# A change to a kernel

A Trainium2 kernel in raw Bass. Each change is traced through the code before it is run; then its result is given, and at the end why.

## The inputs

The reference program's inputs, by name, type and shape:

~~~text
L0_attn_x: float32 [8, 1024, 256]
L0_attn_Wq: float32 [16, 256, 16]
L0_attn_Wk: float32 [16, 256, 16]
L0_attn_Wv: float32 [16, 256, 16]
L0_ffn_Wg: float32 [256, 1024]
L0_ffn_bg: float32 [1024]
L0_ffn_Wu: float32 [256, 1024]
L0_ffn_bu: float32 [1024]
L0_ffn_Wd: float32 [1024, 256]
L0_ffn_bd: float32 [256]
L0_ffn_Wq: float32 [256, 512]
L0_ffn_keys: float32 [4, 64, 2, 64]
L0_ffn_down_embed: float32 [1024, 256]
L0_ffn_up_embed: float32 [1024, 256]
L1_attn_wq: float32 [128, 256]
L1_attn_wk: float32 [128, 256]
L1_attn_wv: float32 [128, 256]
L1_attn_wo: float32 [256, 128]
L1_ffn_Wm: float32 [256, 256]
L1_ffn_bm: float32 [256]
L1_ffn_expert_emb: float32 [32, 16]
L1_ffn_W1: float32 [16, 32, 128]
L1_ffn_b1: float32 [16, 128]
L1_ffn_W2: float32 [16, 128, 32]
L1_ffn_b2: float32 [16, 32]
L1_ffn_Wo: float32 [256, 256]
L1_ffn_bo: float32 [256]
~~~

## The kernel

This version passes the check below. Parts that the changes do not touch are left out, as marked.

~~~python
from contextlib import ExitStack
import numpy as np
import concourse.bass as bass
from concourse import mybir
F32 = mybir.dt.float32
BF16 = mybir.dt.bfloat16
F32R = mybir.dt.float32r
ALU = mybir.AluOpType
ACT = mybir.ActivationFunctionType
AX = mybir.AxisListType
P = 128
D = 256
DC = D // P
T = 1024
KT = T // P
BANK = 512
EPS = 1e-5
FAR = -1e30
def wait(engine, sem, value):
    if not isinstance(value, int) or value > 0:
        engine.wait_ge(sem, value)
# ... lines 22 to 42 left out
def ln_scales(nc, STATS, MEAN, RS, tag, loads=None, consts=None):
    with ExitStack() as ctx:
# ... lines 45 to 47 left out
        with nc.Block() as block:
# ... lines 49 to 57 left out
            def _(dve):
# ... lines 59 to 66 left out
                nc.vector.scalar_tensor_tensor(out=VE, in0=DM, scalar=0.25, in1=VE,
                                               op0=ALU.mult, op1=ALU.add).then_inc(var_ready, 1)
# ... lines 69 to 83 left out
def causal_attention(nc, x, X, STATS, MEAN, RS, B, Wq, Wk, Wv, ident, identb):
    H, HS = Wq.shape[0], Wq.shape[2]
    HH = H // 2
    G = 4
    PARTS_Q = (0, 0, 1, 1, 0, 2)
    PARTS_K = (0, 1, 0, 1, 2, 0)
    K6 = len(PARTS_Q) * HS
    K9 = K6 + 3
    SCALE = 1.0 / float(np.sqrt(D))
    MAXU = sorted(((h, n, qt, kc) for qt in range(KT) for kc in range(qt // 4 + 1)
                   for n in (min(2, BANK // min(BANK, (qt + 1) * P - kc * BANK)),) for h in range(0, G, n)),
                  key=lambda u: (u[0] + u[1], u))
    SCORES = [(g, kt, j, c) for g in range(2) for kt in range(KT) for j in range(G) for c in range(kt // 4, 2)]
    def back_pieces():
        out = []
# ... lines 99 to 113 stand in the diff
            head = VALUES + (projections(third_hf) if third_hf is not None else [])
# ... lines 115 to 122 stand in the diff
                    done += columns[at]
                    at += 1
                after[min(at, len(BACK) - 1)].append(u)
                spent += c
        after[OUT_AT].append(("o", 0))
        after[-1].append(("o", 1))
        return after
    NPT = 8
    with ExitStack() as ctx:
        def sb(name, shape, dt=F32):
            return ctx.enter_context(nc.sbuf_tensor(name, shape, dt))
        def sem(name):
            return ctx.enter_context(nc.semaphore(name))
        wq = sb("wq_sb", [P, DC, H, HS])
        wk = sb("wk_sb", [P, DC, H, HS])
        wv = sb("wv_sb", [P, DC, H, HS])
# ... lines 139 to 141 left out
        V = sb("values", [P, 2, KT, HH, 32])
        QS = sb("q_stack", [P, 2, HH, T], BF16)
        KS = sb("k_stack", [P, 2, HH, T], BF16)
        PT = sb("probsT", [P, NPT, T])
        REM = sb("split_rest", [P, BANK])
        PC = sb("split_parts", [P, 2, 3, BANK], BF16)
        M2 = sb("maxima", [P, HH, KT, 2])
        NM = sb("row_max", [P, 2, G * KT])
# ... lines 150 to 152 left out
        RZ = sb("recip_sum", [P, 4, G])
        XN = OS[:, 0:2 * D].rearrange("p (s d) -> p s d", s=2)
        ON = REM[:, 0:4 * G * HS].rearrange("p (t j d) -> p t j d", t=4, j=G)
        F = [ctx.enter_context(nc.psum_tensor(f"front{i}", [P, BANK], F32)) for i in range(3)]
        ST = [ctx.enter_context(nc.psum_tensor(f"scoresT{i}", [P, BANK], F32)) for i in range(3)]
        PV = ctx.enter_context(nc.psum_tensor("pv", [P, 2 * BANK], F32))
# ... lines 159 to 161 left out
        consts_ready = sem("consts_ready")
# ... lines 163 to 191 left out
        def consts(pool):
            nc.gpsimd.memset(maskq[:, :], 0.0).then_inc(masks_zeroed, 1)
            nc.gpsimd.memset(maskk[:, :], 0.0).then_inc(masks_zeroed, 1)
            nc.gpsimd.memset(V[:, :, :, :, HS:32], 0.0).then_inc(masks_zeroed, 1)
            pool.wait_ge(masks_zeroed, 3)
            nc.gpsimd.memset(KS[K6:K9, :, :, :], 1.0).then_inc(consts_ready, 1)
            pool.wait_ge(consts_ready, 1)
            nc.gpsimd.affine_select(out=maskq[:, :], in_=maskq[:, :], compare_op=ALU.is_ge, fill=FAR,
                                    base=0, pattern=[[-1, P]], channel_multiplier=1).then_inc(consts_ready, 1)
            nc.gpsimd.affine_select(out=maskk[:, :], in_=maskk[:, :], compare_op=ALU.is_ge, fill=FAR,
                                    base=0, pattern=[[1, P]], channel_multiplier=-1).then_inc(consts_ready, 1)
            nc.gpsimd.memset(V[:, :, :, :, HS:HS + 1], 1.0).then_inc(consts_ready, 1)
# ... lines 204 to 249 left out
        def _(pe):
            pe.sem_inc(pv_done, 2)
            pe.wait_ge(weights_in, 16 * 3 * DC)
            pe.wait_ge(consts_ready, 4)
            def fill(unit, base, k, b, hf):
# ... lines 255 to 260 left out
                elif unit == ("p", 0) and hf == 0:
                    pe.wait_ge(front_free, AHEAD + base + k + 3)
# ... lines 263 to 266 left out
                pe.wait_ge(front_free, AHEAD + base + k + 1)
# ... lines 268 to 298 left out
            def turn_out(b, base, k, hf, g):
                pe.wait_ge(out_ready, 4 * b + 2 * hf + g + 2)
                for c in range(2):
                    pe.wait_ge(front_free, AHEAD + base + k + 1)
# ... lines 303 to 308 left out
            def scores(b, hf, g, kt, j):
                h = G * g + j
                if kt == 0 and j == 0:
                    pe.wait_ge(maxrows_in[g], 16 * (2 * b + hf + 1))
                for c in range(kt // 4, 2):
                    i = SCORES.index((g, kt, j, c)) + hf * len(SCORES)
                    pe.wait_ge(probs_ready, SPB * b + i + 1)
                    bank = ST[i % 3]
                    q0 = max(kt * P, c * BANK)
                    at = q0 - c * BANK
                    diag = c == kt // 4
                    mm = nc.tensor.matmul(bank[:, at:BANK], KS[0:K9, hf, h, kt * P:(kt + 1) * P],
                                          QS[0:K9, hf, h, q0:(c + 1) * BANK], start=True, stop=not diag)
# ... lines 322 to 338 stand in the diff
                    if piece[0] == "s":
                        scores(b, hf, *piece[1:])
                    else:
                        values(b, hf, *piece[1:])
                    for unit in after:
                        k = fill(unit, base, k, *((b, hf) if unit[0] == "o" else third if unit[0] in "xp" else following))
                return k
            k0 = 0
            for unit in projections(0) + VALUES:
                k0 = fill(unit, 0, k0, 0, 0)
            for unit in projections(1):
                k0 = fill(unit, 0, k0, 0, 1)
            for unit in MAXIMA:
                k0 = fill(unit, 0, k0, 0, 0)
            if B > 1:
                with pe.Fori(0, B - 1) as b:
# ... lines 355 to 360 left out
        def _(act):
            act.sem_inc(probs_ready, 3)
            act.sem_inc(out_ready, 1)
            with act.Fori(0, B) as b:
                for i, (g, kt, j, c) in enumerate(SCORES + SCORES):
# ... lines 366 to 370 left out
                    q0 = max(kt * P, c * BANK)
# ... lines 372 to 377 left out
                    nc.scalar.activation(OS[:, :], PV[:, :], ACT.Copy).then_inc(out_ready, 1)
        @block.vector
        def _(dve):
            dve.sem_inc(front_free, AHEAD + 3)
            dve.sem_inc(outs_added, 1)
            nc.vector.memset(M2[:, :, :, :], -3e38)
            def norm(b, t):
                nc.vector.tensor_scalar(XN[:, t % 2, :], X[:, KT * b + t, :], MEAN[:, bass.ds(KT * b + t, 1)],
                                        RS[:, bass.ds(KT * b + t, 1)], ALU.subtract, ALU.mult).then_inc(xn_ready, 1)
            def empty(unit, base, k, b, hf):
# ... lines 388 to 397 left out
                dve.wait_ge(front_done, base + k + 1)
# ... lines 399 to 407 left out
                elif kind == "p":
                    u = unit[1]
                    pc = PC[:, u % 2, :, :]
                    wait(dve, parts_stored[u % 2], 16 * (2 * n + u // 2))
                    nc.vector.tensor_copy(pc[:, 0, :], bank[:, :])
                    dve.drain()
                    nc.vector.tensor_tensor(REM[:, :], bank[:, :], pc[:, 0, :], ALU.subtract).then_inc(front_free, 1)
# ... lines 415 to 417 left out
                    nc.vector.tensor_tensor(pc[:, 2, :], REM[:, :], pc[:, 1, :], ALU.subtract).then_inc(parts_ready, 1)
                elif kind == "m":
# ... lines 420 to 422 left out
                    nc.vector.tensor_reduce(M2[:, hs, qt, kc], bank[:, 0:heads * w].rearrange("p (h k) -> p h k", h=heads),
                                            AX.X, ALU.max).then_inc(front_free, 1)
# ... lines 425 to 429 left out
                elif kind == "t":
                    wait(dve, maxp_stored, 16 * (2 * n + unit[1]))
# ... lines 432 to 434 left out
                    nc.vector.scalar_tensor_tensor(out=MREM[:, :], in0=turned, scalar=-1.0, in1=MP[:, 0, :],
                                                   op0=ALU.mult, op1=ALU.subtract).then_inc(front_free, 1)
# ... lines 437 to 439 left out
                    nc.vector.tensor_tensor(MP[:, 2, :], MREM[:, :], MP[:, 1, :], ALU.subtract).then_inc(maxp_ready, 1)
                return k + 1
            def add_out(b, base, k, hf, g):
                for c in range(2):
                    dve.wait_ge(front_done, base + k + 1)
# ... lines 445 to 447 left out
                    nc.vector.tensor_tensor(ON, o[:, :, :, 0:HS], RZ[:, :, :].unsqueeze(3).to_broadcast([P, 4, G, HS]),
                                            ALU.mult).then_inc(front_free, 1)
# ... lines 450 to 452 left out
                    add = nc.vector.tensor_tensor(xs, xs, ON.rearrange("p t j d -> p t (j d)"), ALU.add)
                    k += 1
                add.then_inc(outs_added, 1)
# ... lines 456 to 478 left out
def expert_weights(nc, WQ, KY, DN, loaded, MT, DT, WQT, KB, ident):
    NK, _, H, KD = KY.shape
    NB = DN.shape[1]
    with ExitStack() as ctx:
# ... lines 483 to 485 left out
        zeroed = ctx.enter_context(nc.semaphore("prep_zeroed"))
        PAIRS = [(p, r) for p in range(2) for r in range(H // 2)]
        with nc.Block() as block:
            @block.tensor
            def _(pe):
                pe.wait_ge(loaded, 16 * (DC + 3))
                n = 0
                for s, r in PAIRS:
                    wait(pe, copied, n - 1)
# ... lines 495 to 499 left out
                for s, r in PAIRS:
                    wait(pe, copied, n - 1)
# ... lines 502 to 505 left out
                for c in range(DC):
                    wait(pe, copied, n)
# ... lines 508 to 512 left out
                for b in range(NB):
                    wait(pe, copied, n - 1)
# ... lines 515 to 542 left out
def expert_ffn(nc, X, STATS, MEAN, RS, B, Wg, bg, Wu, bu, Wd, bd, Wq, keys, down, up, ident):
    H, NK, _, KD = keys.shape
    NE = down.shape[0]
# ... lines 546 to 549 left out
    TT = 4
    TM = TT * P
    NM = B * KT // TT
    TOPK = 8
    with ExitStack() as ctx:
        def sb(name, shape, dt=F32):
            return ctx.enter_context(nc.sbuf_tensor(name, shape, dt))
        def sem(name):
            return ctx.enter_context(nc.semaphore(name))
# ... lines 559 to 571 left out
        E = sb("pair_exp", [P, 2, NE])
        S = sb("expert_weight", [P, TT, NE])
        SD = sb("silu_down", [P, NB, TM])
        GS = sb("silu_gate", [P, 2, TM])
# ... lines 576 to 582 left out
        RZ = sb("recip_z", [P, H])
# ... lines 584 to 592 left out
        def loads(sp):
# ... lines 594 to 599 left out
            for dst, src in moves:
                sp.dma_start(dst, src).then_inc(weights_in, 16)
# ... lines 602 to 613 left out
        F = [ctx.enter_context(nc.psum_tensor(f"front0_{i}", [P, BANK], F32)) for i in range(2)]
# ... lines 615 to 724 left out
        def _(pool):
            pool.wait_ge(weights_in, ALL_IN)
            with pool.Fori(0, NM) as m:
                pool.wait_ge(xn_ready, TT * (m + 1))
                xs = X[:, bass.ds(TT * m, TT), :]
                nc.gpsimd.tensor_tensor(xs, xs, bdr[:, :].unsqueeze(1).to_broadcast([P, TT, D]), ALU.add).then_inc(biased, 1)
                for t in range(TT):
                    pool.wait_ge(front_free, 2 * TT * m + TT + t + 3)
                    for h in range(H):
                        pool.wait_ge(a_free, H * TT * m + H * t + h + 1)
                        nc.gpsimd.tensor_tensor(A[:, h, :].rearrange("p (i j) -> p i j", i=NR),
                                                SM[:, t, 0, h, 0:NR].unsqueeze(2).to_broadcast([P, NR, NK]),
                                                SM[:, t, 1, h, :].unsqueeze(1).to_broadcast([P, NR, NK]),
                                                ALU.add).then_inc(a_ready, 1)
        @block.scalar
        def _(act):
            act.wait_ge(weights_in, ALL_IN)
            act.sem_inc(front_free, 2)
            act.sem_inc(dg_free, 2)
# ... lines 744 to 789 left out
        def _(dve):
            dve.wait_ge(weights_in, ALL_IN)
            dve.sem_inc(h_done, 2)
            dve.sem_inc(a_free, H)
            dve.sem_inc(e_free, 2)
            dve.sem_inc(w_ready, 1)
            dve.sem_inc(out_free, 2)
# ... lines 797 to 801 left out
            def tops(m, t):
                dve.wait_ge(front_free, 2 * TT * m + TT + t + 3)
                dve.sem_inc(tiles_begun, 1)
# ... lines 805 to 818 left out
                dve.sem_inc(t8_ready, 1)
# ... lines 820 to 825 left out
            def choose(m, t, h):
                top = T8[:, t % 2, :, :]
                dve.wait_ge(e_ready, H * (TT * m + t) + h + 1)
                nc.vector.scalar_tensor_tensor(out=E[:, h % 2, :], in0=A[:, h, :], scalar=top[:, h, TOPK - 1:TOPK],
                                               in1=E[:, h % 2, :], op0=ALU.is_ge, op1=ALU.mult).then_inc(a_free, 1)
                dve.drain()
                if h == 0:
                    nc.vector.tensor_scalar(S[:, t, :], E[:, 0, :], RZ[:, 0:1], None, ALU.mult).then_inc(e_free, 1)
# ... lines 834 to 843 left out
                nc.vector.tensor_tensor(S[:, t, NE - 1:NE], S[:, t, NE - 1:NE], SUM[:, :], ALU.add).then_inc(s_ready, 1)
            def hidden(m, f):
                dve.wait_ge(u_done, FB * m + f + 1)
                dve.wait_ge(dg_free, (NB + FB) * m + NB + f + 3)
                nc.vector.scalar_tensor_tensor(out=HT[:, f, :], in0=UB[f % 2][:, :], scalar=buc[:, f:f + 1],
                                               in1=GS[:, f % 2, :], op0=ALU.add, op1=ALU.mult).then_inc(h_done, 1)
            def weigh(m, t):
                tok = slice(t * P, (t + 1) * P)
                dve.wait_ge(st_done, TT * m + t + 1)
                nc.vector.tensor_tensor(SD[:, :, tok], SP[:, :, :], SD[:, :, tok], ALU.mult).then_inc(w_ready, 1)
            def add(m, t):
# ... lines 855 to 905 left out
def rotary_attention(nc, X, STATS, MEAN, RS, B, Wq, Wk, Wv, Wo, cos_d, sin_d, ident):
    HD = Wq.shape[0]
# ... lines 908 to 913 left out
    with ExitStack() as ctx:
        def sb(name, shape, dt=F32):
            return ctx.enter_context(nc.sbuf_tensor(name, shape, dt))
        def sem(name):
            return ctx.enter_context(nc.semaphore(name))
        RAW = sb("w_raw", [P, 4, D])
        WT = sb("w_turned", [P, 5, DC, HD])
        WOT = sb("woT", [HD, D])
# ... lines 922 to 929 left out
        V = sb("values1", [P, 2, KT, HD])
        PQ = sb("probs", [P, 2, T])
        PT = sb("probsT1", [P, 2, KT, P])
# ... lines 933 to 936 left out
        RZ = sb("recip_sum1", [P, 4])
        F = [ctx.enter_context(nc.psum_tensor(f"front1_{i}", [P, BANK], F32)) for i in range(2)]
        SC = ctx.enter_context(nc.psum_tensor("scores1", [P, T], F32))
        TP = ctx.enter_context(nc.psum_tensor("turned1", [P, KT, P], F32))
        OP = ctx.enter_context(nc.psum_tensor("pv1", [P, BANK], F32))
# ... lines 942 to 956 left out
        def loads(sp):
            for i, w in enumerate((Wq, Wk, Wv)):
                sp.dma_start(RAW[0:HD, i, :], w).then_inc(weights_in, 16)
# ... lines 960 to 966 left out
        def _(pe):
            pe.sem_inc(turned_done, 2)
            pe.sem_inc(pv_done, 2)
            pe.sem_inc(out_done, 2)
# ... lines 971 to 977 left out
            def fill(b, u):
# ... lines 979 to 1045 left out
        def _(act):
            act.sem_inc(exp_done, 1)
            act.sem_inc(turned_act, 1)
            act.sem_inc(ot_ready, 1)
            with act.Fori(0, B) as b:
                for t in range(KT + 1):
# ... lines 1052 to 1062 left out
                    if t >= 1:
                        act.wait_ge(pv_done, n + 2)
                        act.wait_ge(out_done, n)
                        nc.scalar.activation(OT[:, (t - 1) % 2, :], OP[:, 0:P], ACT.Copy).then_inc(ot_ready, 1)
        @block.vector
        def _(dve):
            dve.sem_inc(front_free, 2)
            dve.sem_inc(turned_dve, 1)
            dve.sem_inc(x_added, 1)
            dve.wait_ge(weights_in, 16 * 6)
            half = HD // 2
            for i in range(4):
                dve.wait_ge(front_done, i + 1)
                if i < 2:
                    src = F[i % 2][:, 0:D].rearrange("p (c h two) -> p c h two", c=DC, two=2)
# ... lines 1078 to 1080 left out
                    nc.vector.tensor_copy(WT[:, 2 * i + 1, :, half:HD], src[:, :, :, 0]).then_inc(front_free, 1)
                else:
                    dst = WT[:, 4, :, :] if i == 2 else WOT[:, :].rearrange("p (c h) -> p c h", c=2)
                    nc.vector.tensor_copy(dst, F[i % 2][:, 0:D].rearrange("p (c h) -> p c h", c=DC)).then_inc(front_free, 1)
            def norm(b, t):
                nc.vector.tensor_scalar(XN[:, t, :], X[:, KT * b + t, :], MEAN[:, bass.ds(KT * b + t, 1)],
                                        RS[:, bass.ds(KT * b + t, 1)], ALU.subtract, ALU.mult).then_inc(xn_ready, 1)
            def empty(b, par, u):
# ... lines 1089 to 1099 left out
                else:
                    _, side, q, swapped = UNITS[u]
                    tok = slice(q * BANK, (q + 1) * BANK)
                    if not swapped:
                        nc.vector.tensor_tensor(RC[:, :], bank[:, :], COS[:, tok], ALU.mult).then_inc(front_free, 1)
# ... lines 1105 to 1110 left out
            def tiles(b, par, last):
                for t in range(KT + 2):
# ... lines 1113 to 1117 left out
                    if t < KT:
# ... lines 1119 to 1122 left out
                        nc.vector.tensor_scalar(NB[:, t % 2:t % 2 + 1], MX[:, t % 2, 0:1], MX[:, t % 2, 1:2], -SCALE,
                                                ALU.max, ALU.mult).then_inc(max_ready, 1)
# ... lines 1125 to 1140 left out
                    if not last:
                        for u in UNITS_AT[t]:
                            empty(b + 1, 1 - par, u)
# ... lines 1144 to 1147 left out
            if B > 2:
                with dve.Fori(0, B // 2 - 1) as i:
                    tiles(2 * i, 0, False)
                    tiles(2 * i + 1, 1, False)
            tiles(B - 2, 0, False)
            tiles(B - 1, 1, True)
def mixture_ffn(nc, X, STATS, MEAN, RS, B, Wm, bm, emb, W1, b1, W2, b2, Wo, bo, out, ident):
    HD, E = emb.shape
    I = W1.shape[2]
    G = P // HD
    HC = D // P
    H = G * HC
    TT = 4
# ... lines 1161 to 1166 stand in the diff
        def sem(name):
            return ctx.enter_context(nc.semaphore(name))
        wm = sb("wm_sb", [P, DC, D])
        wo = sb("wo_sb", [P, HC, D])
        w1 = sb("w1_sb", [P, E, I])
        w1s = sb("w1_stack", [P, E, I], F32R)
        w2 = sb("w2_sb", [I, E, HD])
        embd = sb("emb_diag", [P, G, E])
        bmc = sb("bm_col", [P, HC])
# ... lines 1176 to 1191 stand in the diff
        MK = sb("gate_mask", [P, TT, H, E])
# ... lines 1193 to 1218 stand in the diff
        misc_free = sem("misc_free")
        lm_ready = sem("lm_ready")
        ex_ready = sem("ex_ready")
        gates_ready = sem("gates_ready")
# ... lines 1223 to 1230 stand in the diff
                 (wo[:, :, :], Wo.rearrange("(c p) n -> p c n", p=P)),
                 (w2[:, :, :], W2.rearrange("e i o -> i e o")),
                 (bmc[:, :], bm.rearrange("(c p) -> p c", p=P)),
                 (b1c[:, :], b1.rearrange("e i -> i e")),
                 (bor[:, :], bo.rearrange("(a d) -> a d", a=1).to_broadcast([P, D]))]
        for j in range(G):
            row = slice(HD * j, HD * (j + 1))
            moves += [(w1[row, :, :], W1.rearrange("e d i -> d e i")), (b2c[row, :], b2.rearrange("e o -> o e")),
                      (embd[row, j, :], emb)]
        ALL_IN = 16 * len(moves)
        def loads(sp):
            sp.wait_ge(zeroed, 1)
            for dst, src in moves:
# ... lines 1244 to 1298 stand in the diff
                for c in range(DC):
                    mm = nc.tensor.transpose(MB[:, c * P:(c + 1) * P], XN[:, t, c * P:(c + 1) * P], ident[:, :])
                mm.then_inc(misc_done, 1)
            def project(m, h, k):
                pe.wait_ge(misc_free, k + 1)
                for c in range(DC):
                    mm = nc.tensor.matmul(MB[:, :], wm[:, c, h * P:(h + 1) * P], XT[:, c, :],
                                          start=(c == 0), stop=(c == DC - 1))
                mm.then_inc(misc_done, 1)
            def logits(m, _, k):
                pe.wait_ge(misc_free, k + 1)
                for t in range(TT):
                    for h in range(HC):
                        mm = nc.tensor.matmul(MB[:, t * P + h * G * E:t * P + (h + 1) * G * E],
                                              HX[:, h, t * P:(t + 1) * P], embd[:, :, :], start=True, stop=True)
                mm.then_inc(misc_done, 1)
            def turn_gates(m, _, k):
                pe.wait_ge(gates_ready, m + 1)
                pe.wait_ge(misc_free, k + 1)
                for t in range(TT):
                    mm = nc.tensor.transpose(MB[:, t * P:(t + 1) * P], EXP[:, t, :], ident[:, :])
# ... lines 1320 to 1349 stand in the diff
            front = {"x": turn_x, "h": project, "l": logits, "g": turn_gates}
# ... lines 1351 to 1362 stand in the diff
                    if u in FRONT_AT and FRONT_AT[u][0] != "w" and not last:
                        part, t = FRONT_AT[u]
                        front[part](m + 1, t, k)
                        k += 1
                return k
            k = 0
            for part, t in FRONT:
# ... lines 1370 to 1376 stand in the diff
                with pe.Fori(0, NM // 2 - 1) as i:
# ... lines 1378 to 1388 stand in the diff
                xs = X[:, bass.ds(TT * m, TT), :]
                nc.gpsimd.tensor_tensor(xs, xs, bor[:, :].unsqueeze(1).to_broadcast([P, TT, D]), ALU.add)\
                  .then_inc(biased, 1)
# ... lines 1392 to 1399 stand in the diff
                        nc.gpsimd.tensor_tensor(CM[:, par, hc, :], CM[:, par, hc, :], Y[:, u % 2, :], ALU.add)\
                          .then_inc(y_added, 1)
            with pool.Fori(0, NM // 2) as i:
                sum_up(2 * i, 0)
                sum_up(2 * i + 1, 1)
# ... lines 1405 to 1435 stand in the diff
                                            RS[:, bass.ds(TT * m + t, 1)], ALU.subtract, ALU.mult).then_inc(xn_ready, 1)
            def turn_x(m, t, k):
                dve.wait_ge(misc_done, k + 1)
                nc.vector.tensor_copy(XT[:, :, t * P:(t + 1) * P], MB[:, 0:D].rearrange("p (c t) -> p c t", c=DC))\
                  .then_inc(misc_free, 1)
            def project(m, h, k):
                dve.wait_ge(misc_done, k + 1)
                nc.vector.tensor_scalar(HX[:, h, :], MB[:, :], bmc[:, h:h + 1], None, ALU.add)\
                  .then_inc(misc_free, 1)
                dve.drain()
                wait(dve, slices_stored[h], 16 * m)
                nc.vector.tensor_copy(PCH[:, h, 0, :], HX[:, h, :])
# ... lines 1448 to 1454 stand in the diff
                dve.drain()
                for t in range(TT):
                    for h in range(H):
                        nc.vector.max(M8[:, t, h, :], LS[:, t, h, :])
                dve.drain()
                flat = lambda a: a.rearrange("p t h e -> p (t h) e")
                ls, m8 = flat(LS[:, :, :, :]), flat(M8[:, :, :, :])
                nc.vector.tensor_tensor(flat(LM[:, :, :, :]), ls, m8[:, :, 0:1].to_broadcast([P, TT * H, E]), ALU.subtract)\
# ... lines 1463 to 1491 stand in the diff
                dve.wait_ge(misc_done, k + 1)
# ... lines 1493 to 1514 stand in the diff
                        k += 1
                    if u in FRONT_AT and not last:
                        part, t = FRONT_AT[u]
                        front[part](m + 1, t, k)
                        k += part != "w"
                return k
            def split_w1():
                nc.vector.tensor_copy(w1s[:, :, :], w1[:, :, :])
                dve.drain()
                low = slice(2 * HD, 4 * HD)
                nc.vector.tensor_tensor(w1s[low, :, :], w1[low, :, :], w1s[low, :, :].bitcast(F32), ALU.subtract)\
                  .then_inc(w1_ready, 1)
            norm(0)
            k = 0
# ... lines 1529 to 1541 stand in the diff
    with ExitStack() as ctx:
        zeroed = ctx.enter_context(nc.semaphore("ident_zeroed"))
        made = ctx.enter_context(nc.semaphore("ident_made"))
        with nc.Block() as block:
            @block.gpsimd
            def _(pool):
                for m in (ident, identb):
                    nc.gpsimd.memset(m[:, :], 0.0).then_inc(zeroed, 1)
                pool.wait_ge(zeroed, 2)
                for m in (ident, identb):
                    nc.gpsimd.affine_select(out=m[:, :], in_=m[:, :], compare_op=ALU.not_equal, fill=1.0,
                                            base=0, pattern=[[-1, P]], channel_multiplier=1).then_inc(made, 1)
                pool.wait_ge(made, 2)
def program(nc, a, out):
    B = a["L0_attn_x"].shape[0]
    NT = B * KT
    with ExitStack() as ctx:
        X = ctx.enter_context(nc.sbuf_tensor("x_tiles", [P, NT, D], F32))
# ... lines 1560 to 1599 left out
~~~

## The check

Each version is built for the chip and then run in the instruction-level simulator with its race detector on. The run must end, and the outputs must be finite and agree with the reference within bounds. A version can fail by a data race, a semaphore race, a deadlock, NaN or inf, wrong values, a read of memory that it has not written, or a refusal by the build. The simulator fills memory that was never written with NaN and refuses most reads of bytes that still belong to an earlier tile.

## Change 1, to the kernel above

~~~diff
--- before.py
+++ after.py
@@ -99,15 +99,15 @@
         for g in range(2):
             for kt in range(KT + 1):
                 out += [("s", g, kt, j) for j in range(G) if kt < KT]
-                out += [("v", g, kt - 1, c, j) for c in range((kt - 1) // 4, 2) for j in range(G) if kt > 0]
+                out += [("v", g, kt - 1, c) for c in range((kt - 1) // 4, 2) if kt > 0]
         return out
     def projections(hf):
         return [("x", t) for t in range(KT) if hf == 0] + [("p", u) for u in range(4)]
     VALUES = [("v", q) for q in range(2)]
     MAXIMA = [u for g in range(2) for u in [("m", g, *m) for m in MAXU] + [("t", g)]]
     BACK = back_pieces()
-    FIRST_MAX = 24
-    OUT_AT = len(BACK) // 2 + 14
+    FIRST_MAX = 15
+    OUT_AT = len(BACK) // 2 + 9
     def filling(next_hf, third_hf):
         after = [[] for _ in BACK]
         if next_hf is not None:
@@ -115,8 +115,8 @@
             for i, u in enumerate(head):
                 after[i].append(u)
             cost = [100 + (u[3] * min(BANK, (u[4] + 1) * P - u[5] * BANK) if u[0] == "m" else BANK) for u in MAXIMA]
-            columns = [100 + T - p[2] * P if p[0] == "s" else 100 + (p[3] + 1) * BANK - max(p[2] * P, p[3] * BANK)
-                       for p in BACK]
+            columns = [200 + T - p[2] * P if p[0] == "s" else
+                       300 + 4 * ((p[3] + 1) * BANK - max(p[2] * P, p[3] * BANK)) for p in BACK]
             done, spent, at = 0, 0, FIRST_MAX
             for u, c in zip(MAXIMA, cost):
                 while done * sum(cost) < spent * sum(columns[FIRST_MAX:]):
@@ -322,17 +322,18 @@
                     if diag:
                         mm = nc.tensor.matmul(bank[:, at:at + P], identb[:, :], maskk[:, :], start=False, stop=True)
                     mm.then_inc(scores_ready, 1)
-            def values(b, hf, g, kt, c, j):
+            def values(b, hf, g, kt, c):
                 x = ((2 * hf + g) * KT + kt) * G
-                if c == kt // 4 and j == 0:
+                if c == kt // 4:
                     pe.wait_ge(probs_ready, SPB * b + hf * len(SCORES) + SCORES.index((g, kt, G - 1, 1)) + 4)
                     if kt == 0:
                         pe.wait_ge(out_ready, 4 * b + 2 * hf + g + 1)
                 q0 = max(kt * P, c * BANK)
-                mm = nc.tensor.matmul(PV[32 * j:32 * (j + 1), q0:(c + 1) * BANK], V[:, hf, kt, G * g + j, :],
-                                      PT[:, (x + j) % NPT, q0:(c + 1) * BANK],
-                                      start=(kt == 0), stop=(kt == 4 * c + 3), tile_position=(0, 32 * j))
-                if c == 1 and j == G - 1:
+                for j in range(G):
+                    mm = nc.tensor.matmul(PV[32 * j:32 * (j + 1), q0:(c + 1) * BANK], V[:, hf, kt, G * g + j, :],
+                                          PT[:, (x + j) % NPT, q0:(c + 1) * BANK],
+                                          start=(kt == 0), stop=(kt == 4 * c + 3), tile_position=(0, 32 * j))
+                if c == 1:
                     mm.then_inc(pv_done, 1)
             def step(b, hf, base, k, following, third):
                 for piece, after in zip(BACK, filling(following[1], third[1])):
@@ -1161,6 +1162,9 @@
     TM = TT * P
     NM = B * KT // TT
     NU = HC * E
+    NP = 2 * NU
+    HPB = 3
+    GSLOTS = 8
     with ExitStack() as ctx:
         def sb(name, shape, dt=F32):
             return ctx.enter_context(nc.sbuf_tensor(name, shape, dt))
@@ -1176,16 +1180,13 @@
         b1c = sb("b1_col", [I, E])
         b2c = sb("b2_col", [P, E])
         bor = sb("bo_rows", [P, D])
-        SEL = sb("gate_spread", [3 * HD, E // 2, G, HD], BF16)
         XN = sb("xn2", [P, TT, D])
         XT = sb("xnT2", [P, DC, TM])
         HX = sb("slices", [P, HC, TM])
-        REM = sb("split_rest2", [P, TM])
         PCH = sb("slice_parts", [P, HC, 2, TM], F32R)
-        PCG = sb("gate_parts", [P, 3, TM], BF16)
         HS = sb("slice_stack", [P, 2, H, TM], F32R)
-        GT = sb("gate_stack", [3 * HD, 2, 2 * HC, TM], BF16)
         EXP = sb("gates", [P, TT, P])
+        GTS = sb("gates_turned", [P, TM])
         LS = sb("logits", [P, TT, H, E])
         LM = sb("logits_less_max", [P, TT, H, E])
         EX = sb("gate_exp", [P, TT, H, E])
@@ -1193,26 +1194,23 @@
         M8 = sb("top_logits", [P, TT, H, 8])
         RZ = sb("gate_recip", [P, TT, H])
         GH = sb("gelu_out", [I, 4, 2, TM])
-        GS = sb("gates_spread", [P, 2, TM])
+        GS = sb("gates_spread", [P, GSLOTS, TM])
         Y = sb("gated", [P, 2, TM])
         CM = sb("combined", [P, 2, HC, TM])
-        HP = [ctx.enter_context(nc.psum_tensor(f"hidden{i}", [P, 2, TM], F32)) for i in range(2)]
-        OP = [ctx.enter_context(nc.psum_tensor(f"expert_out{i}", [P, TM], F32)) for i in range(2)]
-        GP = ctx.enter_context(nc.psum_tensor("gate_bank", [P, TM], F32))
+        HP = [ctx.enter_context(nc.psum_tensor(f"hidden{i}", [P, 2, TM], F32)) for i in range(HPB)]
+        OP = ctx.enter_context(nc.psum_tensor("expert_out", [P, TM], F32))
         MB = ctx.enter_context(nc.psum_tensor("misc_bank", [P, TM], F32))
         slice_d = nc.dram_tensor("slice_scratch", [2, 2, D, TM], F32).ap()
-        gate_d = nc.dram_tensor("gate_scratch", [2, 3, P, TM], BF16).ap()
+        gate_d = nc.dram_tensor("gate_scratch", [2, P, TM], F32).ap()
         stored = sem("x_stored")
         slices_ready = sem("slices_ready")
         slices_stored = [sem(f"slices_stored{c}") for c in range(HC)]
         slices_in = sem("slices_in")
-        gparts_ready = sem("gparts_ready")
         gates_stored = sem("gates_stored")
-        gates_in = sem("gates_in")
+        gate_in = [sem(f"gate_in{i}") for i in range(GSLOTS)]
         w1_ready = sem("w1_ready")
         weights_in = sem("weights2_in")
         zeroed = sem("zeroed2")
-        consts_ready = sem("consts2_ready")
         xn_ready = sem("xn2_ready")
         biased = sem("biased2")
         misc_done = sem("misc_done")
@@ -1223,8 +1221,6 @@
         a_done = sem("a_done")
         gelu_done = sem("gelu_done")
         o_done = sem("o_done")
-        g_done = sem("g_done")
-        gs_ready = sem("gs_ready")
         y_ready = sem("y_ready")
         y_added = sem("y_added")
         moves = [(wm[:, :, :], Wm.rearrange("(c p) n -> p c n", p=P)),
@@ -1244,55 +1240,57 @@
                 sp.dma_start(dst, src, allow_slow_non_contiguous=True).then_inc(weights_in, 16)
         def consts(pool):
             nc.gpsimd.memset(embd[:, :, :], 0.0).then_inc(zeroed, 1)
-            pool.wait_ge(zeroed, 1)
-            nc.gpsimd.memset(SEL[:, :, :, :], 0.0).then_inc(consts_ready, 1)
-            pool.wait_ge(consts_ready, 1)
-            for s in range(3):
-                nc.gpsimd.affine_select(out=SEL[:, :, :, :], in_=SEL[:, :, :, :], compare_op=ALU.not_equal, fill=1.0,
-                                        base=-HD * s, pattern=[[-1, E // 2], [-(E // 2), G], [0, HD]],
-                                        channel_multiplier=1).then_inc(consts_ready, 1)
-                pool.wait_ge(consts_ready, s + 2)
         ln_scales(nc, STATS, MEAN, RS, "f1", loads, consts)
         block = ctx.enter_context(nc.Block())
         FRONT = [("x", 0), ("x", 1), ("x", 2), ("x", 3), ("h", 0), ("h", 1), ("l", 0), ("w", 0), ("g", 0)]
-        OUTPUT_AT = dict(zip(range(2, 2 + TT), range(TT)))
-        FRONT_AT = dict(zip((6, 7, 8, 9, 11, 13, 16, 20, 24), FRONT))
-        EXP_AT = 18
+        OUTPUT_AT = dict(zip(range(3, 3 + TT), range(TT)))
+        FRONT_AT = dict(zip((7, 8, 9, 10, 11, 13, 15, 18, 21), FRONT))
+        EXP_AT = 16
+        NORM_AT = 2
+        OUT_STORE_AT, SLICES_AT = 10, 20
         FPB = TT + HC + 2
         def before(m):
             return FPB if isinstance(m, int) and m == 0 else (FPB + TT) * m + FPB - TT
+        tiles_out = out.rearrange("b (t p) d -> p (b t) d", p=P)
         @block.sync
         def _(sp):
-            def front_io(m, par):
+            def slices(m, par):
                 for c in range(HC):
                     sp.wait_ge(slices_ready, HC * m + c + 1)
                     sp.dma_start(slice_d[par, :, c * P:(c + 1) * P, :].rearrange("s r t -> r s t"),
-                                 PCH[:, c, :, :].bitcast(F32))\
-                      .then_inc(slices_stored[c], 16)
+                                 PCH[:, c, :, :].bitcast(F32)).then_inc(slices_stored[c], 16)
                 for c in range(HC):
                     sp.wait_ge(slices_stored[c], 16 * (m + 1))
                 for s, part in enumerate((0, 1, 0, 1)):
                     sp.dma_start(HS[HD * s:HD * (s + 1), par, :, :].bitcast(F32),
                                  slice_d[par, part].rearrange("(h d) t -> d h t", d=HD)).then_inc(slices_in, 16)
-                sp.wait_ge(gparts_ready, m + 1)
-                sp.dma_start(gate_d[par].rearrange("s r t -> r s t"), PCG[:, :, :]).then_inc(gates_stored, 16)
+            def store_gates(m, par):
+                sp.wait_ge(misc_free, before(m) + 1)
+                sp.dma_start(gate_d[par], GTS[:, :]).then_inc(gates_stored, 16)
                 sp.wait_ge(gates_stored, 16 * (m + 1))
-                for s in range(3):
-                    sp.dma_start(GT[HD * s:HD * (s + 1), par, :, :],
-                                 gate_d[par, s].rearrange("(g r) t -> r g t", r=HD)).then_inc(gates_in, 16)
-            with sp.Fori(0, NM // 2) as i:
-                front_io(2 * i, 0)
-                front_io(2 * i + 1, 1)
-            for b in range(B):
-                sp.wait_ge(misc_free, (before(2 * b + 2) if b < B - 1 else before(NM - 1) + TT) + TT + 1)
-                sp.dma_start(out[b].rearrange("(t p) d -> p t d", p=P), X[:, KT * b:KT * (b + 1), :])\
-                  .then_inc(stored, 16)
-            sp.wait_ge(stored, 16 * B)
+            def one_block(m, par, first, last):
+                for u in range(NU):
+                    hc, e = divmod(u, E)
+                    if not first or u >= GSLOTS:
+                        sp.wait_ge(y_ready, NU * m + u - GSLOTS + 2)
+                    spread = gate_d[par].rearrange("(c j e) t -> c e j t", c=HC, e=E)[hc, e].unsqueeze(1)
+                    sp.dma_start(GS[:, u % GSLOTS, :], spread.to_broadcast([G, HD, TM])).then_inc(gate_in[u % GSLOTS], 16)
+                    if u == SLICES_AT and not last:
+                        slices(m + 1, 1 - par)
+                if not last:
+                    store_gates(m + 1, 1 - par)
+            slices(0, 0)
+            store_gates(0, 0)
+            for m in range(NM):
+                one_block(m, m % 2, m == 0, m == NM - 1)
+            for t in range(TT):
+                sp.wait_ge(misc_free, before(NM - 1) + TT + t + 2)
+                sp.dma_start(tiles_out[:, TT * (NM - 1) + t, :], X[:, TT * (NM - 1) + t, :]).then_inc(stored, 16)
+            sp.wait_ge(stored, 16 * (NM - 1 + TT))
         @block.tensor
         def _(pe):
             pe.sem_inc(o_done, 2)
             pe.wait_ge(weights_in, ALL_IN)
-            pe.wait_ge(consts_ready, 4)
             def turn_x(m, t, k):
                 pe.wait_ge(xn_ready, TT * m + t + 1)
                 pe.wait_ge(misc_free, k + 1)
@@ -1320,30 +1318,32 @@
                 mm.then_inc(misc_done, 1)
             def output(m, par, t, k):
                 if t == 0:
-                    pe.wait_ge(y_added, NU * m + NU + 3)
+                    pe.wait_ge(y_added, NU * m + NU + 1)
                 pe.wait_ge(misc_free, k + 1)
                 for h in range(HC):
                     mm = nc.tensor.matmul(MB[:, 0:D], CM[:, par, h, t * P:(t + 1) * P], wo[:, h, :],
                                           start=(h == 0), stop=(h == HC - 1))
                 mm.then_inc(misc_done, 1)
-            def hidden(m, par, u):
+            def hidden(m, par, u, first):
                 hc, e = divmod(u, E)
                 for p in range(2):
-                    pe.wait_ge(gelu_done, 2 * (NU * m + u) + p + 1)
+                    k = 2 * u + p
+                    if k >= HPB:
+                        pe.wait_ge(gelu_done, NP * m + k - HPB + 1)
+                    elif not first:
+                        held = next(i for i in range(NP - 1, 0, -1) if i % HPB == k)
+                        pe.wait_ge(gelu_done, NP * m - NP + held + 1)
                     for j in range(2):
-                        h = G * hc + 2 * p + j
-                        mm = nc.tensor.matmul(HP[p][:, j, :], w1s[:, e, :], HS[:, par, h, :], start=True, stop=True)
+                        mm = nc.tensor.matmul(HP[k % HPB][:, j, :], w1s[:, e, :], HS[:, par, G * hc + 2 * p + j, :],
+                                              start=True, stop=True)
                     mm.then_inc(a_done, 1)
-            def expert_out(m, par, u):
+            def expert_out(m, u):
                 hc, e = divmod(u, E)
                 n = NU * m + u
-                pe.wait_ge(gs_ready, n + 1)
-                nc.tensor.matmul(GP[:, :], SEL[:, e % (E // 2), :, :], GT[:, par, 2 * hc + e // (E // 2), :],
-                                 start=True, stop=True).then_inc(g_done, 1)
-                pe.wait_ge(gelu_done, 2 * n + 4)
                 pe.wait_ge(y_ready, n + 1)
+                pe.wait_ge(gelu_done, 2 * n + 2)
                 for j in range(G):
-                    mm = nc.tensor.matmul(OP[u % 2][HD * j:HD * (j + 1), :], w2[:, e, :],
+                    mm = nc.tensor.matmul(OP[HD * j:HD * (j + 1), :], w2[:, e, :],
                                           GH[:, (2 * u + j // 2) % 4, j % 2, :], start=True, stop=True,
                                           tile_position=(0, HD * j))
                 mm.then_inc(o_done, 1)
@@ -1351,12 +1351,12 @@
             def one_block(m, par, first, last):
                 k = before(m)
                 pe.wait_ge(slices_in, 16 * 4 * (m + 1))
-                pe.wait_ge(gates_in, 16 * 3 * (m + 1))
-                for u in range(NU + 1):
-                    if u < NU:
-                        hidden(m, par, u)
+                for u in range(NU):
+                    hidden(m, par, u, first)
                     if u >= 1:
-                        expert_out(m, par, u - 1)
+                        expert_out(m, u - 1)
+                    elif not first:
+                        expert_out(m - 1, NU - 1)
                     if u in OUTPUT_AT and not first:
                         output(m - 1, 1 - par, OUTPUT_AT[u], k)
                         k += 1
@@ -1370,7 +1370,6 @@
                 if part != "w":
                     front[part](0, t, k)
                     k += 1
-            pe.wait_ge(misc_free, FPB + 1)
             pe.wait_ge(w1_ready, 1)
             one_block(0, 0, True, False)
             if NM > 2:
@@ -1378,11 +1377,12 @@
                     one_block(2 * i + 1, 1, False, False)
                     one_block(2 * i + 2, 0, False, False)
             k = one_block(NM - 1, 1, False, True)
+            expert_out(NM - 1, NU - 1)
             for t in range(TT):
                 output(NM - 1, 1, t, k + t)
         @block.gpsimd
         def _(pool):
-            pool.sem_inc(y_added, 3)
+            pool.sem_inc(y_added, 1)
             pool.wait_ge(weights_in, ALL_IN)
             def sum_up(m, par):
                 pool.wait_ge(xn_ready, TT * (m + 1))
@@ -1392,8 +1392,8 @@
                 for u in range(NU):
                     hc, e = divmod(u, E)
                     n = NU * m + u
-                    pool.wait_ge(y_ready, n + 3)
-                    pool.wait_ge(y_added, n + 3)
+                    pool.wait_ge(y_ready, n + 2)
+                    pool.wait_ge(y_added, n + 1)
                     if e == 0:
                         pool.sem_inc(y_added, 1)
                     else:
@@ -1405,31 +1405,34 @@
         @block.scalar
         def _(act):
             act.wait_ge(weights_in, ALL_IN)
-            act.sem_inc(gelu_done, 2)
             def gate_exp(m):
                 act.wait_ge(lm_ready, m + 1)
                 nc.scalar.activation(EX[:, :, :, :], LM[:, :, :, :], ACT.Exp).then_inc(ex_ready, 1)
-            def one_block(m, last):
+            def one_block(m, first, last):
                 for u in range(NU):
                     for p in range(2):
                         k = 2 * u + p
-                        act.wait_ge(a_done, 2 * NU * m + k + 1)
+                        act.wait_ge(a_done, NP * m + k + 1)
                         act.wait_ge(o_done, NU * m + u + 1)
-                        nc.scalar.activation(GH[:, k % 4, :, :], HP[p][:, :, :], ACT.Gelu, bias=b1c[:, u % E:u % E + 1])\
+                        nc.scalar.activation(GH[:, k % 4, :, :], HP[k % HPB][:, :, :], ACT.Gelu, bias=b1c[:, u % E:u % E + 1])\
                            .then_inc(gelu_done, 1)
                     if u == EXP_AT and not last:
                         gate_exp(m + 1)
+                    if u == OUT_STORE_AT and not first:
+                        act.wait_ge(misc_free, before(m) + TT + 1)
+                        act.dma_start(tiles_out[:, bass.ds(TT * (m - 1), TT), :], X[:, bass.ds(TT * (m - 1), TT), :])\
+                           .then_inc(stored, 16)
             gate_exp(0)
-            if NM > 1:
-                with act.Fori(0, NM - 1) as m:
-                    one_block(m, False)
-            one_block(NM - 1, True)
+            one_block(0, True, False)
+            if NM > 2:
+                with act.Fori(1, NM - 1) as m:
+                    one_block(m, False, False)
+            one_block(NM - 1, False, True)
         @block.vector
         def _(dve):
             dve.wait_ge(weights_in, ALL_IN)
             dve.sem_inc(misc_free, 1)
-            dve.sem_inc(gs_ready, 1)
-            dve.sem_inc(y_ready, 2)
+            dve.sem_inc(y_ready, 1)
             def norm(m):
                 for t in range(TT):
                     nc.vector.tensor_scalar(XN[:, t, :], X[:, TT * m + t, :], MEAN[:, bass.ds(TT * m + t, 1)],
@@ -1448,7 +1451,6 @@
                 dve.drain()
                 nc.vector.tensor_tensor(PCH[:, h, 1, :], HX[:, h, :], PCH[:, h, 0, :].bitcast(F32), ALU.subtract)\
                   .then_inc(slices_ready, 1)
-                dve.drain()
             def logits(m, _, k):
                 dve.wait_ge(misc_done, k + 1)
                 nc.vector.tensor_copy(LS[:, :, :, :], MB[:, :]).then_inc(misc_free, 1)
@@ -1463,29 +1465,20 @@
                   .then_inc(lm_ready, 1)
                 nc.vector.tensor_tensor(flat(MK[:, :, :, :]), ls, m8[:, :, 1:2].to_broadcast([P, TT * H, E]), ALU.is_ge)
             def weigh(m, _, k):
-                flat = lambda a: a.rearrange("p t h e -> p (t h) e")
                 dve.wait_ge(ex_ready, m + 1)
                 nc.vector.tensor_reduce(RZ[:, :, :], EX[:, :, :, :], AX.X, ALU.add)
                 dve.drain()
                 nc.vector.reciprocal(RZ[:, :, :], RZ[:, :, :])
                 nc.vector.tensor_tensor(EX[:, :, :, :], EX[:, :, :, :], MK[:, :, :, :], ALU.mult)
                 dve.drain()
-                for g in range(2):
-                    src = EX[:, :, :, :].rearrange("p t (c j) (g e) -> p g (t c) j e", c=HC, g=2)
-                    dst = EXP[:, :, :].rearrange("p t (c g j e) -> p g (t c) j e", c=HC, g=2, j=G)
-                    rz = RZ[:, :, :].rearrange("p t (c j) -> p (t c) j", c=HC).unsqueeze(3)
-                    mult = nc.vector.tensor_tensor(dst[:, g], src[:, g], rz.to_broadcast([P, TT * HC, G, E // 2]), ALU.mult)
-                mult.then_inc(gates_ready, 1)
+                rz = RZ[:, :, :].rearrange("p t h -> p (t h)").unsqueeze(2)
+                nc.vector.tensor_tensor(EXP[:, :, :].rearrange("p t (h e) -> p (t h) e", e=E),
+                                        EX[:, :, :, :].rearrange("p t h e -> p (t h) e"),
+                                        rz.to_broadcast([P, TT * H, E]), ALU.mult).then_inc(gates_ready, 1)
             def turn_gates(m, _, k):
                 dve.wait_ge(misc_done, k + 1)
                 wait(dve, gates_stored, 16 * m)
-                nc.vector.tensor_copy(PCG[:, 0, :], MB[:, :])
-                dve.drain()
-                nc.vector.tensor_tensor(REM[:, :], MB[:, :], PCG[:, 0, :], ALU.subtract).then_inc(misc_free, 1)
-                dve.drain()
-                nc.vector.tensor_copy(PCG[:, 1, :], REM[:, :])
-                dve.drain()
-                nc.vector.tensor_tensor(PCG[:, 2, :], REM[:, :], PCG[:, 1, :], ALU.subtract).then_inc(gparts_ready, 1)
+                nc.vector.tensor_copy(GTS[:, :], MB[:, :]).then_inc(misc_free, 1)
             def output(m, t, k):
                 if t == 0:
                     dve.wait_ge(biased, m + 1)
@@ -1493,22 +1486,24 @@
                 nc.vector.tensor_tensor(X[:, TT * m + t, :], X[:, TT * m + t, :], MB[:, 0:D], ALU.add)\
                   .then_inc(misc_free, 1)
             def gate_unit(m, par, u):
+                hc, e = divmod(u, E)
                 n = NU * m + u
-                dve.wait_ge(g_done, n + 1)
-                nc.vector.tensor_copy(GS[:, u % 2, :], GP[:, :]).then_inc(gs_ready, 1)
-                dve.drain()
                 dve.wait_ge(o_done, n + 3)
-                dve.wait_ge(y_added, n + 2)
-                hc, e = divmod(u, E)
-                nc.vector.scalar_tensor_tensor(out=Y[:, u % 2, :] if e else CM[:, par, hc, :], in0=OP[u % 2][:, :],
-                                               scalar=b2c[:, e:e + 1], in1=GS[:, u % 2, :], op0=ALU.add, op1=ALU.mult).then_inc(y_ready, 1)
+                dve.wait_ge(gate_in[u % GSLOTS], 16 * (NU // GSLOTS * m + u // GSLOTS + 1))
+                if e:
+                    wait(dve, y_added, n)
+                nc.vector.scalar_tensor_tensor(out=Y[:, u % 2, :] if e else CM[:, par, hc, :], in0=OP[:, :],
+                                               scalar=b2c[:, e:e + 1], in1=GS[:, u % GSLOTS, :], op0=ALU.add,
+                                               op1=ALU.mult).then_inc(y_ready, 1)
             front = {"x": turn_x, "h": project, "l": logits, "w": weigh, "g": turn_gates}
             def one_block(m, par, first, last):
                 k = before(m)
-                for u in range(NU + 1):
+                for u in range(NU):
                     if u >= 1:
                         gate_unit(m, par, u - 1)
-                    if u == 1 and not last:
+                    elif not first:
+                        gate_unit(m - 1, 1 - par, NU - 1)
+                    if u == NORM_AT and not last:
                         norm(m + 1)
                     if u in OUTPUT_AT and not first:
                         output(m - 1, OUTPUT_AT[u], k)
@@ -1529,13 +1524,15 @@
             for part, t in FRONT:
                 front[part](0, t, k)
                 k += part != "w"
-            split_w1()
+                if part == "l":
+                    split_w1()
             one_block(0, 0, True, False)
             if NM > 2:
                 with dve.Fori(0, NM // 2 - 1) as i:
                     one_block(2 * i + 1, 1, False, False)
                     one_block(2 * i + 2, 0, False, False)
             k = one_block(NM - 1, 1, False, True)
+            gate_unit(NM - 1, 1, NU - 1)
             for t in range(TT):
                 output(NM - 1, t, k + t)
 def make_idents(nc, ident, identb):
~~~

### Trace

1. The diff in order.
- Attention: "v" pieces lose `j`; one piece issues four matmuls. `FIRST_MAX` 24→15, `OUT_AT` +14→+9, new cost weights.
- Mixture constants `NP`, `HPB=3`, `GSLOTS=8`. SBUF: `SEL`, `REM`, `PCG`, `GT` go; `GTS` arrives; `GS` grows to 8 slots. PSUM: `HP` ×3, `OP` single, `GP` gone.
- DRAM `gate_d` becomes F32 `[2, P, TM]`; `gate_in[8]` replaces `gates_in`, `g_done`, `gs_ready`, `gparts_ready`, `consts_ready`.
- SP: per-unit broadcast loads into `GS`, `slices`, `store_gates`, final stores by tile. ACT stores the other blocks.
- PE, Pool, ACT, DVE: new counts on `gelu_done`, `y_ready`, `y_added`, and the tail unit moves into the next block.

2. Attention pieces. For g, kt=0..8: 4 "s" pieces for kt<8; "v" pieces c from (kt-1)//4 to 1. For kt=0, (−1)//4 = −1, but `if kt > 0` drops them. Per g: 32 s, plus 4·2+4·1 = 12 v, so 44, and `BACK` is 88. `OUT_AT` = 53. The first half is indices 0..43, so ("o",0) follows second-half piece 9. In the old list, 32+48=80 per g, 160 in all, `OUT_AT` 94, which is second-half index 14.

3. Does PE at ("o",0) wait on something it has not yet issued? `turn_out` waits `out_ready >= 4b+2hf+g+2`, which needs ACT's copy of `PV` for g=0, whose final pv matmul is piece 43. ACT's loop position for that copy is in lines left out. Second-half pieces: kt=0 gives 44..47 s, kt=1 gives 48..51 s, 52..53 v. The v at 52 (kt=0) already waits `out_ready >= 4b+2hf+g+1` with g=1, the value 4b+2hf+2, the same value that turn_out g=0 needs. So that threshold is required before piece 53 ends whatever happens at `OUT_AT`; the new place adds no cycle. The old index 14 had the same relation: pieces 8..15 of the second half were v.

4. Order of units. `columns` for v uses p[2], p[3] = kt, c: the four-tuple ("v", g, kt, c) has them. `head` places one unit after each early piece: VALUES 2 + projections 12 or 4 = 14 at most with `third_hf`; `FIRST_MAX` 15 puts maxima at index 15 or later, behind head. The loop `while done * sum(cost) < spent * sum(columns[FIRST_MAX:])` ends with `min(at, len(BACK)-1)`. Both engines call `filling`, so PE and DVE fill order agree. Does a store or row-load wait depend on the earlier spacing? `maxrows_in` is awaited at the next half's first scores, after all of `after`; order within the list is unchanged. ("o",0) at 53 now interleaves with maxima at a different rank, and front bank index k follows it on both sides.

5. `values`: the first wait now guards c == kt//4 and covers all four j through `SCORES.index((g, kt, G-1, 1))+4`; increment on c==1's last matmul, as before. Four column tiles write `PV` quadrants, each with its own start. `PT` reuse of 8 slots: pv_done still counts one per kt. Closed.

6. PSUM in the mixture: HP 3 × 2 banks (2·512·4 = 4096 B) = 6, OP 1, MB 1: 8 banks, exactly 16 KiB. `E` follows from `MB[:, t*P + h*G*E ...]`: P = H·E. HD: `w1s` stacks 4 HD within P, so HD=32, G=4, HC=2, H=8, E=16, NU=32, NP=64. SBUF: out go SEL (8·4·32·2 = 2048 B), REM 2048, PCG 3072, GT 2·4·512·2 = 8192, total 15360; in come GTS 2048 and six extra GS slots 12288, total 14336. Net shrinkage.

7. `hidden`: k=0..63, bank k%3. For k≥3 wait `gelu_done >= 64m+k-2`, the gelu of k-3: correct with the `sem_inc(2)` gone. For k=0, not first: held = largest i in 63..1 with i%3==0: 63; k=1: 61; k=2: 62. Waits 64m−64+64 = 64m for bank 0, 64m−2, 64m−1. Correct. Gelu 63 of block m−1 is waited at hidden(m,0), before expert_out(m−1,31). Gelu(31) needs `o_done >= 32(m-1)+32`; with preset 2 that is 32(m−1)+30 actual completions, units 0..29: all issued earlier. Closed.

8. `GH` slots: gelu k=2u+p writes k%4, last read by expert_out(u−2); wait n+1 with preset 2 means n−1 completions, so unit n−2 is done. Right.

9. `expert_out` n: `y_ready >= n+1`, preset 1, so n gated units done, freeing single `OP`. `gelu_done >= 2n+2` covers both gelus. DVE `o_done >= n+3` = n+1 actual. Right.

10. `gate_unit`: `gate_in[u%8] >= 16*(4m + u//8 + 1)`. Per block each slot gets 4 loads: at m=0, u=31: 64. Right. SP reuses a slot after `y_ready >= n-8+2`, i.e. n−7 completions, unit n−8 done; for m≥1,u<8 that is the prior block's tail. Each slot semaphore has one DMA in flight. Broadcast source: (j, t) for [hc,e] gives `[G, TM]`, unsqueezed to `[G, 1, TM]` and broadcast `[G, HD, TM]`, 128 rows against the 2-D `GS` destination `[128, 512]`. Does the shape mismatch get refused? Element totals match (65536) and dtype is F32 both sides; a source may repeat. The Trainium skill does not say what the builder demands of shapes. Existing loads such as `gate_d[par, s].rearrange("(g r) t -> r g t")` matched shapes, and `HS` too, so this point stays a small risk. Row order c·64+j·16+e matches `EXP` "(h e)" with h=c·4+j, as do `embd` logits.

11. `Y`/`CM`: DVE for e≥1 waits `y_added >= n`; preset 1, so n−1 units summed, unit n−2's read of `Y[u%2]` finished. For e=0, `CM[par, hc]` is written without a wait: is block m−2's `output` reading it done? DVE itself drained those outputs' `misc_done` in block m−1. Is Pool finished with that CM? Output t=0 waits `y_added >= 32m+33`, all units. Closed. Pool waits `y_ready n+2`, `y_added n+1`. The e==0 `sem_inc` comes from Pool's own queue after the previous add is waited for. Correct.

12. PE/DVE output ordering: `OUTPUT_AT` 3..6, tail expert_out at u=0 and gate at DVE u=0. PE at u=3 waits for Pool on unit (m−1,31), gated by DVE at u=0. Live. `FRONT_AT` 7..21 keeps nine; "w" 18, `EXP_AT` 16 on ACT. Logits at DVE u=15 yield lm_ready; ACT u=16 waits it; PE logits at u=15 follow expert_out 14. ACT gelus to u=15 do not block. DVE weigh at u=18 waits for ex: ACT at u=16 needs `o_done` of unit 14, issued. Closed.

13. SP `slices(m+1)` after the load for u=20 (itself waiting `y_ready` for unit 12), project at 11 and 13; DVE's slices_stored wait is 16·m from the block before. Then `HS[1-par]` is overwritten: its readers, block m−1's hidden, precede gates of this block. SP at slices stalls on projections whose DVE needs gates through unit 12, loaded. PE's project needs `XT` and `misc_free`. Then `store_gates(m+1)` waits `misc_free >= before(m+1)+1`. before(1)=9... `FPB`=8 = TT+HC+2; before(0)=8, before(1)=12+4=16, before(2)=28. Front 0 ends with 8 increments plus preset 1 = 9 = before(0)+1. Block 0 adds 8: 17 = before(1)+1. Block 1: 4 outputs + 8 = 12: 29. Correct, and turn_gates is last in `FRONT`.

14. gate_d[par] overwritten for m+1 while its loads for m−1 are done (y_ready). `GTS` rewrite waits gates_stored 16m. ACT's store waits before(m)+5: four outputs of block m lead the count. Those lead front work at u=3..6. Then X tiles are final; TT·(m−1) addressing matches. `stored` gets NM−1 from ACT plus 4 from SP: 16(NM+3). The final SP wait counts up to the total.

15. First reads: removal of `consts_ready` takes the Pool waits; `embd` zeroing precedes loads through `zeroed`. `split_w1` moved after "l": w1_ready still before PE's block 0. Between "l" and "w": `lm_ready` already given; MK written before weigh. HX in project loses a trailing drain; the second write, `PCH[:, h, 1, :]`, is followed by nothing on DVE that reads that slice. The logits after it read `MB`; `max` follows a drain. LS written and drained. In `weigh`, RZ tensors drain before use; reciprocal and EX multiply are separated from the final multiply by the drain.

16. The removed drain in `gate_unit`: it now reads only `OP`, `GS`, `b2c`, all semaphored. `CM` write by DVE then Pool add: Pool waits y_ready n+2 of later units, including this one.

17. Is NM even and above 2? On PE, Pool and DVE both old and new loops use NM//2, and NM = 16 is even, so the tail parity 1 holds; ACT's Fori(1, NM−1) hands m as a register: `before(m)` = 12m+4, matching 16 at m=1. For m = NM−1 with NM=2, one_block(1) is right.

18. Forecast: counts, slots and banks close throughout. The riskiest new access is the reused `GS` slot behind `sp.wait_ge(y_ready, NU * m + u - GSLOTS + 2)`, which does free unit n−8. Residual doubt is the broadcast shape and left-out attention lines. A pass is expected.

Verdict before the run: it passes the check (chance of passing: 77 in 100).

### Result

The version passed the check. It also gave the right result on a Trainium2 chip.

## Why change 1 passed

A near version failed with a semaphore race:

~~~text
SemaphoreRace: DVE (I-15708) waits for semaphore $203 y_added >= 17, which can be met by Pool (I-14641) (incremented it to 16), Pool (I-14646) (incremented it to 17) and also by Pool (I-14641) (incremented it to 16), Pool (I-14650) (incremented it to 18): on hardware the wait may pass after either.
~~~

From that version to this one (the hunks that bear on the fault; 5 others are left out):

~~~diff
--- before.py
+++ after.py
@@ -1403,8 +1394,8 @@
                     n = NU * m + u
                     pool.wait_ge(y_ready, n + 2)
+                    pool.wait_ge(y_added, n + 1)
                     if e == 0:
                         pool.sem_inc(y_added, 1)
                     else:
-                        pool.wait_ge(y_added, n + 1)
                         nc.gpsimd.tensor_tensor(CM[:, par, hc, :], CM[:, par, hc, :], Y[:, u % 2, :], ALU.add)\
                           .then_inc(y_added, 1)
~~~

The tightest place is the single counter `y_added`, raised both by Pool's adds on completion and by a bare `pool.sem_inc(y_added, 1)` when `e == 0`. DVE reads it with `wait(dve, y_added, n)` before reusing `Y[:, u % 2, :]`. With the preset 1, unit u brings the count to u + 2 in block 0. For n = 17 the wait needs 17, which must mean that unit 15's add has finished reading `Y` slot 1.

This version puts `pool.wait_ge(y_added, n + 1)` before the branch. At unit 16 it waits for 17, so unit 15 is complete before the bare increment makes 18.

The near version had that wait only in the `else`. Its message fits: I-14641 to 16 is likely unit 14, I-14646 to 17 unit 15's add, I-14650 to 18 unit 16's `sem_inc`. Either of the last two could meet `>= 17`, so DVE could overwrite slot 1 while unit 15 still reads it.

The rule that decides is the message's: a wait may not be met by an increment it did not count, unless that increment is ordered after the wait or after the increments the wait counted. The Trainium skill's PSUM page gives the cause: a sequencer instruction waits only for earlier ones to be dispatched, not completed. The near version's loss on a chip is not run.

The trace in hindsight. The forecast was right. Step 11 decided it: the `sem_inc` "comes from Pool's own queue after the previous add is waited for"; step 18 ranked the `GS` slot above it.

Step 13, "before(1)=9", is false: 12·1 + 4 = 16, as the same step then states. Step 4, "`maxrows_in` is awaited at the next half's first scores", holds for g=0 only; `maxrows_in[1]` is awaited at g=1's kt=0, j=0, piece 44, still after that earlier half's `after` lists.

Step 3 leaves ACT's `PV` copy to left-out lines, and step 10 leaves the builder's view of the `[G, HD, TM]` broadcast open. The pass settles that the broadcast is accepted and that the attention order does not deadlock here.

To carry over. When a bare `sem_inc` shares a counter with engine-attached increments on the same queue, and a wait counts an attached increment but not the bare one, check on every branch that a wait for the last attached increment or an explicit drain stands before the bare one, or that the bare one is ordered after each wait that counts that attached increment.
